# A change to a kernel

A Trainium2 kernel in raw Bass. Each change is traced through the code before it is run; then its result is given, and at the end why.

## The inputs

From the reference program:

~~~python
kernel_name = 'mk_hybrid_d2_jaxref_r4_2a8d07'
~~~

The reference program's inputs, by name, type and shape:

~~~text
L0_attn_a_x: float32 [2, 2048, 256]
L0_attn_a_W_in: float32 [256, 512]
L0_attn_a_W_xproj: float32 [256, 128]
L0_attn_a_W_dt: float32 [64, 256]
L0_attn_a_b_dt: float32 [256]
L0_attn_a_W_out: float32 [256, 256]
L0_attn_a_b_out: float32 [256]
L0_attn_a_W_res: float32 [256, 32]
L0_attn_a_A_log: float32 [16]
L0_attn_b_attn_W: float32 [256, 512]
L0_attn_b_attn_b: float32 [512]
L0_attn_b_freq_W: float32 [512, 64]
L0_attn_b_freq_b: float32 [64]
L0_attn_b_out_W: float32 [128, 256]
L0_attn_b_out_b: float32 [256]
L0_attn_b_proj_W: float32 [256, 256]
L0_attn_b_proj_b: float32 [256]
L0_attn_b_identity: float32 [256]
L0_ffn_slot_init: float32 [64, 256]
L0_ffn_w1: float32 [512, 128]
L0_ffn_b1: float32 [128]
L0_ffn_w2: float32 [128, 64]
L0_ffn_b2: float32 [64]
L0_ffn_tau: float32 [1]
L0_ffn_Wih: float32 [768, 256]
L0_ffn_Whh: float32 [768, 256]
L0_ffn_bih: float32 [768]
L0_ffn_bhh: float32 [768]
L0_ffn_wq: float32 [256, 64]
L0_ffn_bq: float32 [64]
L0_ffn_wk: float32 [256, 64]
L0_ffn_bk: float32 [64]
L0_ffn_wv: float32 [256, 256]
L0_ffn_bv: float32 [256]
L0_ffn_ln_g: float32 [256]
L0_ffn_ln_b: float32 [256]
L0_ffn_wvp: float32 [256, 256]
L0_ffn_bvp: float32 [256]
L0_ffn_wo: float32 [256, 256]
L0_ffn_bo: float32 [256]
L1_attn_a_W_in: float32 [1024, 256]
L1_attn_a_conv_w: float32 [512, 4]
L1_attn_a_conv_b: float32 [512]
L1_attn_a_k_ssm: float32 [512, 1024]
L1_attn_a_D_skip: float32 [512]
L1_attn_a_W_out: float32 [256, 512]
L1_attn_b_Wq: float32 [256, 256]
L1_attn_b_Wk: float32 [256, 256]
L1_attn_b_Wv: float32 [256, 256]
L1_attn_b_Wo: float32 [256, 256]
L1_ffn_W1: float32 [1024, 256]
L1_ffn_b1: float32 [1024]
L1_ffn_W2: float32 [256, 1024]
L1_ffn_b2: float32 [256]
~~~

## The kernel

This version passes the check below. Parts that the changes do not touch are left out, as marked.

~~~python
import numpy as np
from contextlib import ExitStack
import concourse.bass as bass
from concourse import mybir
F32 = mybir.dt.float32
I32 = mybir.dt.int32
ACT = mybir.ActivationFunctionType
ALU = mybir.AluOpType
AX = mybir.AxisListType
P = 128
B, T, D = 2, 2048, 256
NT = B * T // P
TB = T // P
# ... lines 14 to 31 left out
    def sem(self, name):
        self.sems.append(self.nc.alloc_semaphore(f"{self.name}_{name}"))
        return self.sems[-1]
# ... lines 35 to 59 left out
def layernorm_phase(nc, env, name, natural=None, measured=False):
    G, QT = 4, 8
    GROUPS, QUARTERS = NT // G, NT // QT
# ... lines 63 to 135 left out
                            last = nc.tensor.transpose(tp[g % 2][k][:, (t % G) * P:(t % G + 1) * P], xn[:, t, k * P:(k + 1) * P], env["ident"][:, :])
                    last.then_inc(tp_done, 1)
N, R = 16, 64
E = 4
J = D // E
CS = 32
# ... lines 142 to 146 left out
def scan_inputs_phase(nc, env):
    ins, xnT, table, gate = env["ins"], env["xnT"], env["table"], env["gate"]
# ... lines 149 to 151 left out
    with Phase(nc, "prep") as ph:
# ... lines 153 to 180 left out
        silu_done, gate_done = ph.sem("silu_done"), ph.sem("gate_done")
        r_done, r_copied, dt_done = ph.sem("r_done"), ph.sem("r_copied"), ph.sem("dt_done")
        abs_done, exp_done, log_done = ph.sem("abs_done"), ph.sem("exp_done"), ph.sem("log_done")
# ... lines 184 to 187 left out
        with nc.Block() as block:
# ... lines 189 to 220 left out
            def _(pe):
# ... lines 222 to 224 left out
                with pe.Fori(0, TURNS) as i:
# ... lines 226 to 244 left out
                    for b in range(B):
                        for q in range(6):
                            dst = (p_t0[b * N * E:(b + 1) * N * E, q, :] if q < 4 else p_t1[b * N * E:(b + 1) * N * E, q - 4, :])
# ... lines 248 to 336 left out
DVE_STEP = ["c0", "c1", "w0", "w1", "sq0", "sq1", "r2", "n2", "bx0", "bx1", "uw0", "uw1", "h0", "h1", "nh", "hp", "dot", "dl", "F", "s", "V"]
ACT_STEP = ["al", "l", "M", "ln2", "E", "rsq", "L1", "R", "th2", "l2", "mag", "lnh", "nsq", "lm", "lnn", "ru", "rs", "cm"]
PE_STEP = ["carrier", "y"]
STEPS = {"dve": (DVE_STEP, "h0"), "act": (ACT_STEP, "l2"), "pe": (PE_STEP, "carrier")}
def scan_phase(nc, env):
    ins, table, gate, gated = env["ins"], env["table"], env["gate"], env["xnT"]
    scratch = env["scratch"]
    NCH, CHUNKS = T // CS, 8
# ... lines 345 to 350 left out
    with Phase(nc, "scan") as ph:
# ... lines 352 to 390 left out
        with nc.Block() as block:
            @block.sync
            def _(sp):
# ... lines 394 to 399 left out
                def load(par, t0):
                    for b in range(B):
                        for e in range(E):
                            src = scratch[b, bass.ds(t0, CS), e * 2 * J:(e + 1) * 2 * J].unsqueeze(0).to_broadcast([N, CS, 2 * J])
                            dst = step_in[b * N * E + e:(b + 1) * N * E:E, par, :, :, :].rearrange("p t f j -> p t (f j)")
# ... lines 405 to 536 left out
            def _(dve):
# ... lines 538 to 585 left out
                with dve.Fori(0, NCH // CHUNKS) as i:
                    for q in range(CHUNKS):
# ... lines 588 to 591 left out
                        for k in range(CS):
# ... lines 593 to 608 left out
                            if k == CS - 1:
                                dve.wait_ge(dma_in[nxt], (i * (CHUNKS // 2) + (q + 1) // 2 + 1) * (DMAS * 16))
# ... lines 611 to 625 left out
def scan_output_phase(nc, env):
    ins, x, gated, stats = env["ins"], env["x"], env["xnT"], env["ln_stats"]
    U, BANKS, BT_ = 2, 8, 8
    with Phase(nc, "yout") as ph:
# ... lines 630 to 632 left out
        loaded, biased, o_done, added, measured = (ph.sem(n) for n in ("loaded", "biased", "o_done", "added", "measured"))
        with nc.Block() as block:
# ... lines 635 to 639 left out
            def _(pe):
                pe.wait_ge(loaded, 32)
                for u in range(NT // U):
# ... lines 643 to 649 left out
                    last.then_inc(o_done, 1)
            @block.vector
            def _(dve):
# ... lines 653 to 660 left out
                for u in range(NT // U):
                    dve.wait_ge(o_done, u + 1)
# ... lines 663 to 672 left out
        env["gate"] = ph.sb("gate", [P, 2, B, T])
# ... lines 674 to 676 left out
SLOTS, TOPK = 64, 8
# ... lines 678 to 682 left out
        self.sem, self.names = sem, names.split()
# ... lines 684 to 696 left out
def route_phase(nc, env, name):
    ins, xnT, xn, alphaT = env["ins"], env["xnT"], env["xn"], env["alphaT"]
    G = 4
    with Phase(nc, name) as ph:
# ... lines 701 to 730 left out
        ex_done, picked_done, inv_done, alpha_done = ph.sem("ex_done"), ph.sem("picked_done"), ph.sem("inv_done"), ph.sem("alpha_done")
# ... lines 732 to 735 left out
        with nc.Block() as block:
# ... lines 737 to 760 left out
            def _(pe):
# ... lines 762 to 773 left out
                with pe.Fori(0, turns_a) as i:
# ... lines 775 to 781 left out
                    for s in range(2):
# ... lines 783 to 785 left out
                        for g in range(G):
                            dst = p_l[s][:, g * SLOTS:(g + 1) * SLOTS]
# ... lines 788 to 803 left out
                                last = nc.tensor.transpose(p_t[s][0:SLOTS, g * P:(g + 1) * P], alpha[:, s, g, :], env["ident"][:, :])
# ... lines 805 to 837 left out
            def _(dve):
                chain.after(dve, "abs_tau")
                nc.vector.tensor_scalar(abs_tau[:, :], abs_tau[:, :], 0.1, None, ALU.add).then_inc(inv_done, 1)
                dve.wait_ge(inv_done, 1)
# ... lines 842 to 851 left out
                for b in range(B):
                    with dve.Fori(0, turns_b) as i:
                        for s in range(2):
# ... lines 855 to 869 left out
                            nc.vector.reciprocal(inv[:, s, :], total[:, s, :]).then_inc(inv_done, 1)
                            dve.wait_ge(inv_done, n + 2)
# ... lines 872 to 876 left out
def slot_phase(nc, env, name):
# ... lines 878 to 880 left out
    with Phase(nc, name) as ph:
# ... lines 882 to 886 left out
        mask = ph.sb("mask", [P, P])
# ... lines 888 to 901 left out
        with nc.Block() as block:
            @block.sync
            def _(sp):
# ... lines 905 to 915 left out
                sp.dma_start(mask[:, :], ins["c_slot_mask"]).then_inc(loaded, 16)
# ... lines 917 to 922 left out
                        last = nc.tensor.transpose(dst[:, k * P:(k + 1) * P], src[:, k * P:(k + 1) * P], env["ident"][:, :])
# ... lines 924 to 1008 left out
def expand_phase(nc, env, name):
    ins, x, alphaT, values, stats = env["ins"], env["x"], env["alphaT"], env["slot_values"], env["ln_stats"]
    U, BANKS = 2, 8
    with Phase(nc, name) as ph:
        p_o = [ph.ps(f"p_o{k}", [P, U, D]) for k in range(BANKS)]
        loaded, o_done, added, measured = (ph.sem(n) for n in ("loaded", "o_done", "added", "measured"))
        with nc.Block() as block:
# ... lines 1016 to 1020 left out
            def _(pe):
                pe.wait_ge(loaded, 16 * B)
                for u in range(NT // U):
# ... lines 1024 to 1028 left out
                    last.then_inc(o_done, 1)
            @block.vector
            def _(dve):
# ... lines 1032 to 1035 left out
                for u in range(NT // U):
                    dve.wait_ge(o_done, u + 1)
# ... lines 1038 to 1060 left out
GT = 512
# ... lines 1062 to 1116 left out
                    last = nc.tensor.transpose(p_a[:, k * P:(k + 1) * P], mix[:, k * P:(k + 1) * P], env["ident"][:, :])
# ... lines 1118 to 1165 left out
def mix_levels_phase(nc, env):
    ins, parts, mix, mix_bias, q_out = env["ins"], env["parts"], env["mix"], env["mix_bias"], env["q_out"]
    GP = GT // P
    W = D + 2 * NF
    with Phase(nc, "mix") as ph:
        sel = ph.sb("sel", [P, 2, P])
        g = ph.sb("g", [P, 2, GT])
        turns, off, red, arg, sc = (ph.sb(n, [P, 2, GT]) for n in ("turns", "off", "red", "arg", "sc"))
# ... lines 1174 to 1180 left out
        f_done, g_done, red_done, arg_done, sc_done = (ph.sem(n) for n in ("f_done", "g_done", "red_done", "arg_done", "sc_done"))
        z_done, zb_done, max_done, inv_done, scaled_done = (ph.sem(n) for n in ("z_done", "zb_done", "max_done", "inv_done", "scaled_done"))
        q_done, t_done, parts_done = ph.sem("q_done"), ph.sem("t_done"), ph.sem("parts_done")
        REDUCE = 4
        with nc.Block() as block:
# ... lines 1186 to 1190 left out
            def _(pe):
                def freqs(level, j, m):
# ... lines 1193 to 1196 left out
                    pe.wait_ge(g_done, m + 1)
# ... lines 1198 to 1222 left out
                            last = nc.tensor.transpose(p_t[j % 2][:, k * P:(k + 1) * P], scaled[:, j % 2, k, :], env["ident"][:, :])
                        last.then_inc(t_done, 1)
            @block.scalar
            def _(act):
                def bias(j, m):
                    act.wait_ge(f_done, m + 1)
                    nc.scalar.activation(g[:, j % 2, :], p_f[j % 2][:, :], ACT.Identity, bias=env["freq_bias"][:, 0:1]).then_inc(g_done, 1)
# ... lines 1230 to 1235 left out
                act.sem_inc(g_done, 2)
# ... lines 1237 to 1240 left out
                with act.Fori(0, LEVELS) as level:
                    for j in range(NG):
# ... lines 1243 to 1245 left out
                        act.wait_ge(inv_done, m + 1)
# ... lines 1247 to 1267 left out
            def _(dve):
                def reduce(j, m):
                    s = j % 2
                    dve.wait_ge(g_done, m + 3)
                    nc.vector.tensor_scalar(turns[:, s, :], g[:, s, :], 1.0 / (2.0 * np.pi), ROUND, ALU.mult, ALU.add).then_inc(red_done, 1)
                    dve.wait_ge(red_done, m * REDUCE + 1)
                    nc.vector.tensor_scalar(off[:, s, :], turns[:, s, :], ROUND, -TWO_PI_HI, ALU.subtract, ALU.mult).then_inc(red_done, 1)
                    dve.wait_ge(red_done, m * REDUCE + 2)
                    nc.vector.tensor_tensor(red[:, s, :], g[:, s, :], off[:, s, :], ALU.add).then_inc(red_done, 1)
                    dve.wait_ge(red_done, m * REDUCE + 3)
                    nc.vector.scalar_tensor_tensor(red[:, s, :], off[:, s, :], TWO_PI_LO / TWO_PI_HI, red[:, s, :], ALU.mult, ALU.add).then_inc(red_done, 1)
# ... lines 1279 to 1281 left out
                with dve.Fori(0, LEVELS) as level:
                    for j in range(NG):
# ... lines 1284 to 1295 left out
                        nc.vector.reciprocal(inv[:, s, :], big[:, s, :]).then_inc(inv_done, 1)
                        reduce(j + 2, m + 2)
def mix_output_phase(nc, env):
# ... lines 1299 to 1301 left out
    with Phase(nc, "mix1") as ph:
# ... lines 1303 to 1309 left out
        loaded, biased, v_done, v_copied, q_done, y_done, o_done, added, measured = (
            ph.sem(n) for n in ("loaded", "biased", "v_done", "v_copied", "q_done", "y_done", "o_done", "added", "measured"))
        with nc.Block() as block:
# ... lines 1313 to 1320 left out
            def _(pe):
                pe.wait_ge(loaded, 16 * (3 + KD))
                def outward(u):
                    pe.wait_ge(y_done, (u + 1) * KD)
                    for t in range(U):
# ... lines 1326 to 1330 left out
                        if t % 2:
                            last.then_inc(o_done, 1)
                for u in range(UNITS):
# ... lines 1334 to 1339 left out
                    for c in range(KD):
                        if u:
                            pe.wait_ge(y_done, (u - 1) * KD + c + 1)
                        for t in range(U):
                            last = nc.tensor.matmul(p_q[c][:, t * P:(t + 1) * P], q_out[:, u * U + t, c * P:(c + 1) * P], env["ident"][:, :], start=True, stop=True)
# ... lines 1345 to 1349 left out
            def _(act):
                act.wait_ge(loaded, 16 * (3 + KD))
                for u in range(UNITS):
                    for c in range(KD):
                        act.wait_ge(v_done, u * KD + c + 1)
                        if u >= 2:
                            act.wait_ge(y_done, (u - 2) * KD + c + 1)
                        nc.scalar.activation(vT[:, u % 2, c, :], p_v[c][:, :], ACT.Identity, bias=b_v[:, c:c + 1]).then_inc(v_copied, 1)
            @block.vector
            def _(dve):
# ... lines 1360 to 1363 left out
                def add(u):
                    dve.wait_ge(biased, u + 1)
                    for h in range(2):
                        dve.wait_ge(o_done, u * 2 + h + 1)
# ... lines 1368 to 1373 left out
                for u in range(UNITS):
                    bias(u)
                    for c in range(KD):
                        dve.wait_ge(v_copied, u * KD + c + 1)
                        dve.wait_ge(q_done, u * KD + c + 1)
                        if u >= 2:
                            dve.wait_ge(o_done, (u - 1) * 2)
                        nc.vector.tensor_tensor(yT[:, u % 2, c, :], vT[:, u % 2, c, :], p_q[c][:, :], ALU.mult).then_inc(y_done, 1)
# ... lines 1382 to 1405 left out
def ternary_phase(nc, env, name):
    ins, x, xnT = env["ins"], env["x"], env["xnT"]
    GP = GT // P
    with Phase(nc, name) as ph:
# ... lines 1410 to 1424 left out
        o_done, added, measured = ph.sem("o_done"), ph.sem("added"), ph.sem("measured")
# ... lines 1426 to 1429 left out
        with nc.Block() as block:
# ... lines 1431 to 1438 left out
            def _(pe):
# ... lines 1440 to 1442 left out
                for n in range(NG):
# ... lines 1444 to 1457 left out
                    for f in range(FT):
                        pe.wait_ge(h_low, n * FT + f + 1)
                        for g in range(GP):
# ... lines 1461 to 1463 left out
                            if f == FT - 1:
                                last.then_inc(o_done, 1)
            @block.scalar
            def _(act):
# ... lines 1468 to 1483 left out
                for n in range(NG):
                    for f in range(FT):
# ... lines 1486 to 1490 left out
                        if n and f == 0:
                            act.wait_ge(o_done, n * GP)
# ... lines 1493 to 1502 left out
            def _(dve):
# ... lines 1504 to 1517 left out
                def add(n):
                    for g in range(GP):
                        dve.wait_ge(o_done, n * GP + g + 1)
# ... lines 1521 to 1553 left out
CH = 2 * D
CT = CH // P
TAPS = 4
KT = 1024
NB = 256
# ... lines 1559 to 1564 left out
CU = CT // 2
CW = CU * P
def long_filter_phase(nc, env):
    ins, spectra, forward = env["ins"], env["filter_spectra"], env["forward"]
    with Phase(nc, "filter") as ph:
# ... lines 1570 to 1575 left out
        with nc.Block() as block:
            @block.sync
            def _(sp):
# ... lines 1579 to 1581 left out
                sp.dma_start(env["inverse"][:, :, :, :], ins["c_inverse"]).then_inc(loaded, 16)
# ... lines 1583 to 1595 left out
            def _(act):
                for l in range(KB):
                    for mt in range(2):
                        for c in range(2):
                            q = l * 4 + mt * 2 + c
                            act.wait_ge(k_done, q + 1)
                            nc.scalar.activation(k_spec[:, l, mt, c, :], p_k[q % 8][:, :], ACT.Copy).then_inc(k_copied, 1)
            @block.vector
            def _(dve):
                dve.wait_ge(loaded, 64)
                nc.vector.tensor_tensor(taps[0:1, 0, :], taps[0:1, 0, :], skip[:, :], ALU.add).then_inc(skip_added, 1)
                for l in range(LAGS):
                    dve.wait_ge(k_copied, 4 * min(l + 1, KB))
                    for mt in range(2):
                        for c in range(2):
                            minus = (mt + c) % 2 == 0
                            dst, shifted = (turned if c else spectra[:, :, :, 0, :])[:, l, mt, :], k_spec[:, max(l - 1, 0), mt, 1 - c, :]
                            if l == 0:
                                nc.vector.tensor_copy(dst, k_spec[:, l, mt, c, :]).then_inc(summed, 1)
                            elif l == KB:
                                nc.vector.tensor_scalar(dst, shifted, -1.0 if minus else 1.0, None, ALU.mult).then_inc(summed, 1)
                            else:
                                nc.vector.tensor_tensor(dst, k_spec[:, l, mt, c, :], shifted, ALU.subtract if minus else ALU.add).then_inc(summed, 1)
# ... lines 1619 to 1621 left out
def convolution_phase(nc, env):
    ins, x, xnT = env["ins"], env["x"], env["xnT"]
    G, forward, inverse = env["filter_spectra"], env["forward"], env["inverse"]
# ... lines 1625 to 1627 left out
    with Phase(nc, "conv") as ph:
        w_in = ph.sb("w_in", [P, KD, 2 * CH])
        w_out = ph.sb("w_out", [P, CT, D])
        conv_w, conv_b = ph.sb("conv_w", [P, CT, TAPS]), ph.sb("conv_b", [P, CT])
        zeros = ph.sb("zeros", [P, CU, HALO])
        xT = ph.sb("xT", [P, 2, CU, HALO + NB])
        u = ph.sb("u", [P, CU, NB])
# ... lines 1635 to 1637 left out
        z_spec = ph.sb("z_spec", [P, 2, 2, CW])
        gate = ph.sb("gate", [P, CU, NB])
        p_x, p_i, p_g = (ph.ps(n, [P, CU, NB]) for n in ("p_x", "p_i", "p_g"))
# ... lines 1641 to 1646 left out
        multiplied, z_made = ph.sem("multiplied"), ph.sem("z_made")
        g_done, gate_done, i_done, y_done, o_done, added = (ph.sem(n) for n in ("g_done", "gate_done", "i_done", "y_done", "o_done", "added"))
# ... lines 1649 to 1653 left out
        def ops_before(n):
            return sum(2 * lags(j) - 1 for j in range(n))
        def inside(n):
            return 0 <= n < UNITS
        with nc.Block() as block:
# ... lines 1659 to 1669 left out
            def _(pe):
                pe.wait_ge(loaded, 16 * DMAS)
                def project(n, first, dst):
                    h, b, i = place(n)
                    for ct in range(CU):
                        ch = first + h * CW + ct * P
                        for k in range(KD):
                            last = nc.tensor.matmul(dst[:, ct, :], w_in[:, k, ch:ch + P], xnT[:, k, b * T + i * NB:b * T + (i + 1) * NB],
                                                    start=(k == 0), stop=(k == KD - 1))
                    return last
                for n in range(-2, UNITS + 1):
                    if inside(n - 1):
                        pe.wait_ge(z_made, 2 * n)
                        if n - 1:
                            pe.wait_ge(y_done, n - 1)
                        for ct in range(CU):
                            for mt in range(2):
                                for c in range(2):
                                    last = nc.tensor.matmul(p_i[:, ct, :], z_spec[:, mt, c, ct * P:(ct + 1) * P], inverse[:, mt, c, :],
                                                            start=(mt + c == 0), stop=(mt + c == 2))
                        last.then_inc(i_done, 1)
                        if n - 1:
                            pe.wait_ge(gate_done, n - 1)
                        project(n - 1, CH, p_g).then_inc(g_done, 1)
                    if inside(n + 1):
                        pe.wait_ge(u_done, n + 2)
                        if n + 1:
                            pe.wait_ge(rows_done, n + 1)
                        for ct in range(CU):
                            for t in range(BT):
                                last = nc.tensor.transpose(p_t[:, t, ct * P:(ct + 1) * P], u[:, ct, t * P:(t + 1) * P], env["ident"][:, :])
                        last.then_inc(t_done, 1)
                    if inside(n + 2):
                        if n + 2:
                            pe.wait_ge(x_copied, n + 2)
                        project(n + 2, 0, p_x).then_inc(x_done, 1)
                    if inside(n + 1):
                        pe.wait_ge(rows_done, n + 2)
                        for q in range(2 * FORMS):
                            if n + 1 and q % 2 == 0:
                                pe.wait_ge(f_copied, (n + 1) * BANKS - BANKS + q // 2 + 1)
                            for k in range(BT):
                                last = nc.tensor.matmul(p_f[q // 2][:, q % 2, :], forward[:, k, q // FORMS, q % FORMS, :], rows_u[:, k, :], start=(k == 0), stop=(k == BT - 1))
                            if q % 2:
                                last.then_inc(f_done, 1)
                    if inside(n - 1):
                        pe.wait_ge(y_done, n)
                        if n - 1:
                            pe.wait_ge(added, n - 1)
                        h = place(n - 1)[0]
                        for t in range(BT):
                            for k in range(CU):
                                last = nc.tensor.matmul(p_o[:, t, :], gate[:, k, t * P:(t + 1) * P], w_out[:, h * CU + k, :], start=(k == 0), stop=(k == CU - 1))
                        last.then_inc(o_done, 1)
            @block.scalar
            def _(act):
                nc.scalar.preload_act_table_set(SILU)
                act.wait_ge(loaded, 16 * DMAS)
                act.wait_ge(zeroed, 1)
                for n in range(-2, UNITS + 1):
                    if inside(n + 1):
                        act.wait_ge(filtered, (n + 2) * (CU * HALO))
                        nc.scalar.activation(u[:, :, :], u[:, :, :], ACT.Silu).then_inc(u_done, 1)
                    if inside(n - 1):
                        act.wait_ge(g_done, n)
                        if n - 1:
                            act.wait_ge(o_done, n - 1)
                        nc.scalar.activation(gate[:, :, :], p_g[:, :, :], ACT.Silu).then_inc(gate_done, 1)
                    if inside(n + 1):
                        act.wait_ge(t_done, n + 2)
                        nc.scalar.activation(rows_u[:, :, :], p_t[:, :, :], ACT.Copy).then_inc(rows_done, 1)
                    if inside(n + 2):
                        m = n + 2
                        h, b, i = place(m)
                        if m >= 2:
                            act.wait_ge(filtered, (m - 1) * (CU * HALO))
                        if m:
                            act.wait_ge(x_copied, m)
# ... lines 1748 to 1755 left out
                        for ct in range(CU):
                            c = h * CU + ct
                            nc.scalar.activation(u[:, ct, :], xT[:, m % 2, ct, 0:NB], ACT.Identity, scale=conv_w[:, c, 0:1], bias=conv_b[:, c:c + 1]).then_inc(first_done, 1)
                    if inside(n + 1):
                        slot = place(n + 1)[2] % RING
                        if inside(n):
                            held = [lags(n) - 1 - l for l in range(lags(n)) if (place(n)[2] - l) % RING == slot]
                            read = ops_before(n) + sum(max(2 * idx, 1) for idx in held)
                            if read:
                                act.wait_ge(multiplied, read)
                        for q in range(BANKS):
                            act.wait_ge(f_done, (n + 1) * BANKS + q + 1)
                            nc.scalar.activation(spec[:, slot, :, :, :].rearrange("p m f c -> p (m f) c")[:, 2 * q:2 * q + 2, :], p_f[q][:, :, :], ACT.Copy).then_inc(f_copied, 1)
            @block.vector
            def _(dve):
                dve.wait_ge(loaded, 16 * DMAS)
                def gated(n):
                    dve.wait_ge(i_done, n + 1)
                    dve.wait_ge(gate_done, n + 1)
                    nc.vector.tensor_tensor(gate[:, :, :], p_i[:, :, :], gate[:, :, :], ALU.mult).then_inc(y_done, 1)
                def add(n):
                    h, b, i = place(n)
                    dve.wait_ge(o_done, n + 1)
# ... lines 1779 to 1782 left out
                for n in range(-1, UNITS):
                    if inside(n + 1):
                        m = n + 1
                        h = place(m)[0]
                        for j in range(1, TAPS):
                            for ct in range(CU):
                                c = h * CU + ct
                                if j == 1:
                                    dve.wait_ge(first_done, m * CU + ct + 1)
                                else:
                                    dve.wait_ge(filtered, m * (CU * HALO) + (j - 2) * CU + ct + 1)
                                nc.vector.scalar_tensor_tensor(u[:, ct, :], xT[:, m % 2, ct, j:j + NB], conv_w[:, c, j:j + 1], u[:, ct, :],
                                                               ALU.mult, ALU.add).then_inc(filtered, 1)
                    if inside(n - 2):
                        add(n - 2)
                    if inside(n):
                        h, b, i = place(n)
                        base, count = ops_before(n), lags(n)
                        for idx in range(count):
                            l = count - 1 - idx
                            dve.wait_ge(f_copied, (n - l + 1) * BANKS)
                            if idx == 0 and n:
                                dve.wait_ge(z_made, 2 * n)
                            if base + idx:
                                dve.wait_ge(multiplied, base + max(2 * idx - 1, 0))
                            nc.vector.tensor_tensor((term if idx else total)[:, :, :, :], spec[:, (i - l) % RING, :, :, :], G[:, l, :, :, h * CW:(h + 1) * CW],
                                                    ALU.mult).then_inc(multiplied, 1)
                            if idx:
                                dve.wait_ge(multiplied, base + 2 * idx)
                                nc.vector.tensor_tensor(total[:, :, :, :], total[:, :, :, :], term[:, :, :, :], ALU.add).then_inc(multiplied, 1)
                            if inside(n - 1) and idx == min(2, count - 1):
                                gated(n - 1)
                        dve.wait_ge(multiplied, base + 2 * count - 1)
                        if n:
                            dve.wait_ge(i_done, n)
                        nc.vector.tensor_tensor(z_spec[:, :, 0, :], total[:, :, 0, :], total[:, :, 2, :], ALU.subtract).then_inc(z_made, 1)
                        nc.vector.tensor_tensor(z_spec[:, :, 1, :], total[:, :, 0, :], total[:, :, 1, :], ALU.add).then_inc(z_made, 1)
                add(UNITS - 2)
                gated(UNITS - 1)
                add(UNITS - 1)
def convolution_layer(nc, env):
    layernorm_phase(nc, env, "ln_c", measured=True)
    with Phase(nc, "convolution") as ph:
        env["filter_spectra"] = ph.sb("filter_spectra", [P, LAGS, 2, FORMS, CH])
        env["forward"] = ph.sb("forward", [P, BT, 2, FORMS, P])
        env["inverse"] = ph.sb("inverse", [P, 2, 2, NB])
        long_filter_phase(nc, env)
        convolution_phase(nc, env)
HEADS, HD = 16, 16
THETA = 10000.0
PARTS = 3
HG = 4
GROUPS = B * HEADS // HG
TERMS = [(0, 0), (0, 1), (0, 2), (1, 0), (1, 1), (2, 0)]
ROWS = len(TERMS) * HD
VW = 32
BF16 = mybir.dt.bfloat16
def attention_inputs_phase(nc, env):
    ins, xnT, v, scratch = env["ins"], env["xnT"], env["v"], env["qk_scratch"]
    GP = GT // P
    UNITS = 4
    with Phase(nc, "qkv") as ph:
# ... lines 1845 to 1857 left out
        with nc.Block() as block:
            @block.sync
            def _(sp):
                for n, name in enumerate(names):
# ... lines 1862 to 1866 left out
                for b in range(B):
                    with sp.Fori(0, GB) as i:
                        for u in range(UNITS):
                            m = (b * GB + i) * UNITS + u
                            sp.wait_ge(last_done, m + 1)
                            dst = scratch[u // 2, b, :, u % 2 * P:(u % 2 + 1) * P, bass.ds(i * GT, GT)].rearrange("r p t -> p r t")
                            sp.dma_start(dst, parts[:, u % 2, :, :]).then_inc(stored[u % 2], 16)
# ... lines 1874 to 1934 left out
def attention_phase(nc, env):
    ins, v, out, scratch = env["ins"], env["v"], env["attended"], env["qk_scratch"]
    CHUNKS = T // GT
    GP = GT // P
    UNITS = HG * TB
    STEPS = [(c, kt) for c in range(CHUNKS) for kt in range(GP * (c + 1))]
    STEP_PAIRS = 2 * len(STEPS)
# ... lines 1942 to 1944 left out
    def queries(n):
        c, kt = STEPS[n]
        return GT - max(kt - GP * c, 0) * P
# ... lines 1948 to 1950 left out
    def spread():
        room = sum(queries(n) for n in range(FIRST_STEP, LAST_STEP + 1))
        cost = [piece_width(u) + P for u in range(len(PIECES))]
        found, u, due = {n: [] for n in range(len(STEPS))}, 0, 0.0
        for n in range(FIRST_STEP, LAST_STEP + 1):
            due += queries(n) / room * sum(cost)
            while u < len(PIECES) and (sum(cost[:u]) + cost[u] / 2 < due or n == LAST_STEP):
# ... lines 1958 to 1964 left out
    for it in range(GROUPS):
        for n, (c, kt) in enumerate(STEPS):
            for u in FOUND[n] if it + 1 < GROUPS else []:
                USES[("piece", it + 1, u)] = len(USES)
            if it * CHUNKS + c and kt == 1:
                USES[("turned", it * CHUNKS + c - 1)] = len(USES)
    USES[("turned", GROUPS * CHUNKS - 1)] = len(USES)
    LAST_USE = {m: max(k for use, k in USES.items() if use[:2] == ("piece", m)) for m in range(1, GROUPS)}
    def row_runs(it):
        first = it * HG % SLOTS_QK
        return [(0, HG)] if first + HG <= SLOTS_QK else [(0, SLOTS_QK - first), (SLOTS_QK - first, HG)]
    def rows_in(it):
        return sum(len(row_runs(m)) for m in range(it + 1)) * PARTS * 16
    def slot(it, h):
        return (it * HG + h) % SLOTS_QK
    with Phase(nc, "attn") as ph:
        def half(name, shape):
            return ph.stack.enter_context(nc.sbuf_tensor(f"attn_{name}", shape, BF16))
        qT, kT = half("qT", [ROWS + PARTS, SLOTS_QK, T]), half("kT", [ROWS + PARTS, SLOTS_QK, T])
        ident, mask = half("ident", [P, P]), half("mask", [P, 2, P])
        o_sum = ph.sb("o_sum", [P, GT])
# ... lines 1986 to 1988 left out
        pT = [ph.sb(f"pT{k}", [P, 2, GT]) for k in range(4)]
        top_pieces = ph.sb("top_pieces", [P, UNITS, CHUNKS])
        spare = env["ln_stats"][:, :, :].rearrange("p n s -> p (n s)")
        top, top_rest = spare[:, 0:UNITS], spare[:, UNITS:2 * UNITS]
        top_parts = half("top_parts", [P, PARTS, UNITS])
        top_rows = half("top_rows", [UNITS, PARTS, P])
        inv = ph.sb("inv", [P, GP, HG])
        ps = ph.ps("ps", [P, 8, GT])
        loaded, filled, masked = ph.sem("loaded"), ph.sem("filled"), ph.sem("masked")
        qk_in = [ph.sem(f"qk_in{k}") for k in range(SLOTS_QK)]
        v_in, score_done, top_read, top_done, top_t, top_copied, top_in = (
            ph.sem(n) for n in ("v_in", "score_done", "top_read", "top_done", "top_t", "top_copied", "top_in"))
        s_done, exp_done, pv_done, o_copied, o_t, inv_done = (
            ph.sem(n) for n in ("s_done", "exp_done", "pv_done", "o_copied", "o_t", "inv_done"))
        TOP_BANK, SUM_BANK = 4, 7
        LOADS = 2 * len(TERMS)
        with nc.Block() as block:
            @block.sync
            def _(sp):
                def load(it, h):
                    k, b, first = slot(it, h), it // (GROUPS // B), (it % (GROUPS // B) * HG + h) * HD
                    for w, dst in enumerate((qT, kT)):
                        for n, term in enumerate(TERMS):
                            src = scratch[w, b:b + 1, term[w], first:first + HD, :].rearrange("o d t -> d o t")
                            sp.dma_start(dst[n * HD:(n + 1) * HD, k:k + 1, :], src).then_inc(qk_in[k], 16)
                def move_rows(it):
                    sp.wait_ge(top_copied, it + 1)
                    for r in range(PARTS):
                        for h0, h1 in row_runs(it):
                            dst = qT[ROWS + r:ROWS + r + 1, slot(it, h0):slot(it, h0) + h1 - h0, :].rearrange("o h t -> o (h t)")
                            sp.dma_start(dst, top_rows[h0 * TB:h1 * TB, r, :]).then_inc(top_in, 16)
# ... lines 2020 to 2025 left out
                for it in range(GROUPS - 1):
                    if it:
                        sp.wait_ge(s_done, it * STEP_PAIRS)
                    for h in range(1, HG):
                        if h > 1:
                            sp.wait_ge(s_done, it * STEP_PAIRS + 2 * (FIRST_OF_HEAD[h] - FETCH_AHEAD))
                        load(it + 1, h)
                    if it + 2 < GROUPS:
                        sp.wait_ge(s_done, it * STEP_PAIRS + 2 * (FIRST_OF_HEAD[HG - 1] + FETCH_AHEAD))
                        load(it + 2, 0)
                    move_rows(it + 1)
                sp.wait_ge(top_in, rows_in(GROUPS - 1))
                for k in range(SLOTS_QK):
                    sp.wait_ge(qk_in[k], len(range(k, GROUPS * HG, SLOTS_QK)) * (LOADS * 16))
            @block.gpsimd
            def _(pool):
# ... lines 2042 to 2044 left out
                    nc.gpsimd.memset(vs[s][:, :, :, HD:VW], 0.0).then_inc(filled, 1)
                pool.wait_ge(filled, 3)
                for s in range(2):
                    nc.gpsimd.memset(vs[s][:, :, :, HD:HD + 1], 1.0).then_inc(filled, 1)
                def copy_v(it):
                    b, hg = it // (GROUPS // B), it % (GROUPS // B)
                    src = v[:, b * TB:(b + 1) * TB, hg * (HG * HD):(hg + 1) * (HG * HD)]
                    nc.gpsimd.tensor_copy(vs[it % 2][:, :, :, 0:HD], src.rearrange("p t (h d) -> p t h d", d=HD)).then_inc(v_in, 1)
                copy_v(0)
                copy_v(1)
                for it in range(GROUPS - 2):
                    pool.wait_ge(pv_done, (it + 1) * len(STEPS))
                    copy_v(it + 2)
            @block.tensor
            def _(pe):
                pe.wait_ge(masked, 2)
                def unit(u):
                    h, j = u // TB, u % TB
                    if j == 0:
                        pe.wait_ge(qk_in[h], LOADS * 16)
                    if u >= 2:
                        pe.wait_ge(top_read, u - 1)
                    q = qT[0:ROWS, h, j * P:(j + 1) * P]
                    for n in range(0, (j + 1) * P, GT):
# ... lines 2069 to 2071 left out
                        if diagonal:
                            last = nc.tensor.matmul(place[:, width - P:width], ident[:, :], mask[:, 0, :], start=False, stop=True)
# ... lines 2074 to 2086 left out
                def top_transposed(m):
                    pe.wait_ge(top_done, (m + 1) * 5)
                    for r in range(PARTS):
                        last = nc.tensor.matmul(ps[0:UNITS, TOP_BANK, r * P:(r + 1) * P], top_parts[:, r, :], ident[:, :], start=True, stop=True)
                    last.then_inc(top_t, 1)
                def scores(it, n, pair):
                    c, kt = STEPS[n]
                    off = max(kt - GP * c, 0) * P
                    if it or n:
                        pe.wait_ge(exp_done, it * STEP_PAIRS + 2 * n + pair - 1)
                    for h in (2 * pair, 2 * pair + 1):
                        dst = ps[:, h, :]
                        k = kT[:, slot(it, h), kt * P:(kt + 1) * P]
                        q = qT[:, slot(it, h), c * GT + off:(c + 1) * GT]
                        last = nc.tensor.matmul(dst[:, off:], k, q, start=True, stop=kt < GP * c)
                        if kt >= GP * c:
                            last = nc.tensor.matmul(dst[:, off:off + P], ident[:, :], mask[:, 1, :], start=False, stop=True)
                    last.then_inc(s_done, 1)
                def values(it, n):
                    c, kt = STEPS[n]
                    off, chunk = max(kt - GP * c, 0) * P, it * CHUNKS + c
                    pe.wait_ge(exp_done, it * STEP_PAIRS + 2 * n + 2)
                    if n == 0:
                        pe.wait_ge(v_in, it + 1)
                    if kt == 0 and chunk:
                        pe.wait_ge(o_copied, chunk)
                    for h in range(HG):
                        last = nc.tensor.matmul(ps[h * VW:(h + 1) * VW, SUM_BANK, off:], vs[it % 2][:, kt, h, :], pT[(2 * n + h // 2) % 4][:, h % 2, off:],
                                                start=(kt == 0), stop=(kt == GP * (c + 1) - 1))
                    last.then_inc(pv_done, 1)
                def turned(chunk):
                    pe.wait_ge(o_copied, chunk + 1)
                    place = top_place(("turned", chunk))
                    for g in range(GP):
                        last = nc.tensor.transpose(place[:, g * P:(g + 1) * P], o_sum[:, g * P:(g + 1) * P], env["ident"][:, :])
                    last.then_inc(o_t, 1)
# ... lines 2123 to 2126 left out
                for it in range(GROUPS):
                    pe.wait_ge(top_in, rows_in(it))
                    for n, (c, kt) in enumerate(STEPS):
                        found, chunk = FOUND[n] if it + 1 < GROUPS else [], it * CHUNKS + c
                        places = [[u for k, u in enumerate(found) if 4 * k // len(found) == place] for place in range(4)]
# ... lines 2132 to 2139 left out
                        elif it:
                            values(it - 1, len(STEPS) - 1)
                        for u in places[2] + places[3]:
                            piece(it + 1, u)
                        if chunk and kt == 1:
                            turned(chunk - 1)
                        if n == LAST_STEP + 1 and it + 1 < GROUPS:
                            top_transposed(it + 1)
                values(GROUPS - 1, len(STEPS) - 1)
                turned(GROUPS * CHUNKS - 1)
            @block.scalar
            def _(act):
# ... lines 2152 to 2157 left out
                def copy_sums(chunk):
                    steps = chunk // CHUNKS * len(STEPS) + sum(GP * (k + 1) for k in range(chunk % CHUNKS + 1))
                    act.wait_ge(pv_done, steps)
                    if chunk:
                        act.wait_ge(o_t, chunk)
                    nc.scalar.activation(o_sum[:, :], ps[:, SUM_BANK, :], ACT.Copy).then_inc(o_copied, 1)
                copy_top(0)
                for it in range(GROUPS):
                    for n, (c, kt) in enumerate(STEPS):
                        off, step = max(kt - GP * c, 0) * P, it * len(STEPS) + n
                        for pair in range(2):
                            act.wait_ge(s_done, 2 * step + pair + 1)
                            if step >= 2 and pair == 0:
                                act.wait_ge(pv_done, step - 1)
                            nc.scalar.activation(pT[(2 * n + pair) % 4][:, :, off:], ps[:, 2 * pair:2 * pair + 2, off:], ACT.Exp).then_inc(exp_done, 1)
                        if step and kt == 0:
                            copy_sums(it * CHUNKS + c - 1)
# ... lines 2175 to 2178 left out
            def _(dve):
                dve.wait_ge(loaded, 32)
                nc.vector.tensor_copy(ident[:, :], env["ident"][:, :]).then_inc(masked, 1)
                nc.vector.tensor_copy(mask[:, :, :], mask_in[:, :, :]).then_inc(masked, 1)
# ... lines 2183 to 2212 left out
                def divide(chunk):
# ... lines 2214 to 2218 left out
                    dve.wait_ge(o_t, chunk + 1)
                    nc.vector.reciprocal(inv[:, :, :], turned[:, :, :, HD]).then_inc(inv_done, 1)
                    dve.wait_ge(inv_done, chunk + 1)
                    dst = out[:, b * TB + c * GP:b * TB + (c + 1) * GP, hg * (HG * HD):(hg + 1) * (HG * HD)].rearrange("p g (h d) -> p g h d", d=HD)
                    nc.vector.tensor_tensor(dst, turned[:, :, :, 0:HD], inv[:, :, :].unsqueeze(3).to_broadcast([P, GP, HG, HD]), ALU.mult).then_inc(top_read, 1)
# ... lines 2224 to 2237 left out
def attention_output_phase(nc, env):
    ins, x, y, stats = env["ins"], env["x"], env["attended"], env["ln_stats"]
    U, SLOTS_T = 2, 3
    with Phase(nc, "attn_out") as ph:
# ... lines 2242 to 2245 left out
        loaded, t_done, yt_done, o_done, added, measured = (ph.sem(n) for n in ("loaded", "t_done", "yt_done", "o_done", "added", "measured"))
        UNITS = NT // U
        with nc.Block() as block:
# ... lines 2249 to 2252 left out
            def _(pe):
# ... lines 2254 to 2258 left out
                            last = nc.tensor.matmul(p_t[u % SLOTS_T][:, t, k, :], y[:, u * U + t, k * P:(k + 1) * P], env["ident"][:, :], start=True, stop=True)
# ... lines 2260 to 2263 left out
                for u in range(UNITS):
# ... lines 2265 to 2272 left out
                    last.then_inc(o_done, 1)
            @block.scalar
            def _(act):
                for u in range(UNITS):
                    act.wait_ge(t_done, u + 1)
                    if u >= SLOTS_T:
                        act.wait_ge(o_done, u - SLOTS_T + 1)
                    nc.scalar.activation(yT[:, u % SLOTS_T, :, :, :], p_t[u % SLOTS_T][:, :, :, :], ACT.Copy).then_inc(yt_done, 1)
            @block.vector
            def _(dve):
# ... lines 2283 to 2286 left out
                for u in range(UNITS):
                    dve.wait_ge(o_done, u + 1)
# ... lines 2289 to 2344 left out
def program(nc, env):
    with ExitStack() as stack:
# ... lines 2347 to 2349 left out
        env["scratch"] = nc.dram_tensor("scan_scratch", (B, T + PAD, 2 * D), F32, kind="Internal").ap()
# ... lines 2351 to 2364 left out
~~~

## The check

Each version is built for the chip and then run in the instruction-level simulator with its race detector on. The run must end, and the outputs must be finite and agree with the reference within bounds. A version can fail by a data race, a semaphore race, a deadlock, NaN or inf, wrong values, a read of memory that it has not written, or a refusal by the build. The simulator fills memory that was never written with NaN and refuses most reads of bytes that still belong to an earlier tile.

## Change 1, to the kernel above

~~~diff
--- before.py
+++ after.py
@@ -1973,6 +1973,8 @@
     def row_runs(it):
         first = it * HG % SLOTS_QK
         return [(0, HG)] if first + HG <= SLOTS_QK else [(0, SLOTS_QK - first), (SLOTS_QK - first, HG)]
+    def cleared_by(it, n):
+        return 2 * (it * CHUNKS * GP + sum(kt >= GP * c for c, kt in STEPS[:n + 1]))
     def rows_in(it):
         return sum(len(row_runs(m)) for m in range(it + 1)) * PARTS * 16
     def slot(it, h):
@@ -1998,8 +2000,8 @@
         qk_in = [ph.sem(f"qk_in{k}") for k in range(SLOTS_QK)]
         v_in, score_done, top_read, top_done, top_t, top_copied, top_in = (
             ph.sem(n) for n in ("v_in", "score_done", "top_read", "top_done", "top_t", "top_copied", "top_in"))
-        s_done, exp_done, pv_done, o_copied, o_t, inv_done = (
-            ph.sem(n) for n in ("s_done", "exp_done", "pv_done", "o_copied", "o_t", "inv_done"))
+        s_done, exp_done, later_cleared, pv_done, o_copied, o_t, inv_done = (
+            ph.sem(n) for n in ("s_done", "exp_done", "later_cleared", "pv_done", "o_copied", "o_t", "inv_done"))
         TOP_BANK, SUM_BANK = 4, 7
         LOADS = 2 * len(TERMS)
         with nc.Block() as block:
@@ -2052,9 +2054,18 @@
                     nc.gpsimd.tensor_copy(vs[it % 2][:, :, :, 0:HD], src.rearrange("p t (h d) -> p t h d", d=HD)).then_inc(v_in, 1)
                 copy_v(0)
                 copy_v(1)
-                for it in range(GROUPS - 2):
-                    pool.wait_ge(pv_done, (it + 1) * len(STEPS))
-                    copy_v(it + 2)
+                for it in range(GROUPS):
+                    if it >= 2:
+                        pool.wait_ge(pv_done, (it - 1) * len(STEPS))
+                        copy_v(it)
+                    for n, (c, kt) in enumerate(STEPS):
+                        if kt >= GP * c:
+                            off = (kt - GP * c) * P
+                            for pair in range(2):
+                                pool.wait_ge(exp_done, it * STEP_PAIRS + 2 * n + pair + 1)
+                                block = pT[(2 * n + pair) % 4][:, :, off:off + P]
+                                nc.gpsimd.affine_select(out=block, in_=block, pattern=[[0, 2], [1, P]], compare_op=ALU.is_ge, fill=0.0,
+                                                        base=0, channel_multiplier=-1).then_inc(later_cleared, 1)
             @block.tensor
             def _(pe):
                 pe.wait_ge(masked, 2)
@@ -2098,14 +2109,14 @@
                         dst = ps[:, h, :]
                         k = kT[:, slot(it, h), kt * P:(kt + 1) * P]
                         q = qT[:, slot(it, h), c * GT + off:(c + 1) * GT]
-                        last = nc.tensor.matmul(dst[:, off:], k, q, start=True, stop=kt < GP * c)
-                        if kt >= GP * c:
-                            last = nc.tensor.matmul(dst[:, off:off + P], ident[:, :], mask[:, 1, :], start=False, stop=True)
+                        last = nc.tensor.matmul(dst[:, off:], k, q, start=True, stop=True)
                     last.then_inc(s_done, 1)
                 def values(it, n):
                     c, kt = STEPS[n]
                     off, chunk = max(kt - GP * c, 0) * P, it * CHUNKS + c
                     pe.wait_ge(exp_done, it * STEP_PAIRS + 2 * n + 2)
+                    if kt >= GP * c:
+                        pe.wait_ge(later_cleared, cleared_by(it, n))
                     if n == 0:
                         pe.wait_ge(v_in, it + 1)
                     if kt == 0 and chunk:
~~~

### Trace

**1. The hunks.**
- `cleared_by(it, n)` is a new count over `STEPS`, `CHUNKS` and `GP`.
- The semaphore tuple gains `later_cleared`, with its string in the same position.
- The GpSimd program's value-copy loop is widened to all `GROUPS`. It now also runs `affine_select` in place on blocks of `pT`, incrementing `later_cleared`.
- `scores` loses the masking matmul on diagonal steps, and its one matmul gets `stop=True`. This touches PSUM banks `ps[:, h, :]`, h = 0..3.
- `values` waits on `later_cleared` on diagonal steps.

**2. The numbers.** T = 2048 and GT = 512, so CHUNKS = 4 and GP = 4. STEPS has 4+8+12+16 = 40 entries, so STEP_PAIRS = 80. GROUPS = 2·16/4 = 8. Each chunk has 4 diagonal steps (kt = 4c..4c+3), so a group has 16. Those are n = 0..3, 8..11, 20..23 and 36..39.

**3. Does `cleared_by` agree with the increments?** GpSimd makes 2 increments per diagonal step.
- it=0, n=0: 2·(0+1) = 2, the two pairs of step 0.
- it=0, n=3: 8. At n=8 the count is 10, since steps 4 to 7 add nothing.
- it=3, n=20: 2·(48+9) = 114. GpSimd has made 96 in three groups, 16 from chunks 0 and 1, and 2 now, which is 114.
- it=7, n=39: 2·(112+16) = 256, which equals the total of 8·32.

Only GpSimd raises this semaphore. Each increment rides on its own instruction, and the Trainium skill says that instruction completes only when all eight cores have finished their writes, with each core strictly FIFO. No other increment can meet a wait early.

**4. Is the mask the right way round?** `matmul(dst[:, off:], k, q)` puts keys on partitions and queries on the free dimension. Partition p is key kt·128+p. Column off+j is query c·512+(kt−4c)·128+j = kt·128+j. The select's value is 0 + (−1)·p + 0·pair + 1·j, tested with `is_ge`. Entries with j ≥ p stay and the rest become 0.0, so the diagonal j = p is kept. That is causal. Pattern `[[0, 2], [1, P]]` has the counts of the block [P, 2, P]. For c=0, kt=3, off = 384 and the block is 384:512, the last 128 columns, inside GT. Columns beyond off+P are later queries and need no mask. Columns below off are not read, because `values` reads `off:` too.

**5. Is the operand legal for GpSimd?** `pT` comes from `ph.sb`, so it is in SBUF, and PSUM is not touched. Dim 0 is all 128 partitions, and the later dims step within a row. The operation is elementwise in place, so each core reads and writes its own 16 partitions and the hazard of one core reading another's output does not arise. The Trainium skill does not describe this select instruction's argument rules, so a small risk of a build refusal remains.

**6. Does the new local `block` break the decorators?** `block = pT[...]` is assigned inside `def _(pool)`, so it is local to that function. `@block.tensor` and the later decorators use the enclosing name, which stays the Block object.

**7. Who writes the block before GpSimd reads it?** The ScalarE `Exp` on `pT[(2 * n + pair) % 4][:, :, off:]` does. GpSimd waits for `exp_done` ≥ it·80+2n+pair+1. For it=0, n=0, pair=0 that is 1, the first exp. For it=1, n=8, pair=1 it is 98, and that exp is number 80+16+1+1 = 98. The write is complete before the read.

**8. Can the matmul in `values` read before the clear?** Step 0 waits for `exp_done` 2 and `later_cleared` 2. Step 4 is full, and GpSimd never touches its tiles at that step. Step 39 of group 0 is issued in group 1 as `values(it - 1, len(STEPS) - 1)` and waits for 32, which covers both of its pairs. Ordered.

**9. Can a later exp overwrite a tile under GpSimd?** Step 2 uses slots 0 and 1, as step 0 did. ScalarE waits for `pv_done` ≥ step−1 = 1 on pair 0. That increment comes from `values(0, 0)`, which itself waited for `later_cleared` 2. Pair 1 follows on the same queue. Step 10 waits for `pv_done` 9, meaning step 8's values, which waited for 10. Across groups, 40 steps × 2 is a multiple of 4, so global step 40 reuses step 38's slots. It waits for `pv_done` 39, and that values call waited for the clear. Every diagonal clear therefore precedes its slot's next exp.

**10. Does the value copy keep its ordering?** Before, `copy_v(2)` waited for 40. Now it=2 waits for (2−1)·40 = 40, and it=7 waits for 240, where the old loop at it=5 also had 240. Buffer `vs[it % 2]` was last read by group it−2, whose 40 steps end exactly at that count. Total copies are still 8.

**11. Deadlock?** GpSimd at group 2 first finishes group 1's clears, which need only group 1's exps. Those need the scores, and `pv_done` from values two steps back. Group 1's values need `v_in` 2, given before the loop, and clears that are already behind in the GpSimd order. `copy_v(2)` then needs `pv_done` 40, which the PE reaches early in group 1. `values(2, 0)` needs `v_in` 3 and a clear of step 0 of group 2. Both come from GpSimd in that order, and the clear's exp waits on no group 2 values. No cycle appears. Lines 2132 to 2139, which place `scores` and most `values`, are left out. The visible wrap-around call and the ScalarE waits fit values issued a step behind scores.

**12. PSUM.** The remaining matmul has `start=True`, so it overwrites the columns it writes. Exp reads exactly `off:`. The bank is reused only after the unchanged `exp_done` wait. `mask[:, 1, :]` is now unread but still written. `mask[:, 0, :]` still serves the top pieces, and `masked` still reaches 2.

**13. Can unmasked future scores overflow exp?** The subtracted top appears to be the causal maximum, since pieces run only to (j+1)·P with a masked diagonal. A future key can therefore exceed it and give exp above 1. Inf in fp32 would need an excess near 88. With heads of 16 terms on a normalised input such a gap looks unlikely, though the weights' scale is not printed. The fill is a selection, so a large finite value becomes exactly 0 before the sums, and both the value columns and the ones column see zero.

**14. Weighing.** No fault is certain. What remains possible is exp overflow on the way and a builder rule for the select. The riskiest new access is GpSimd's in-place write of `pT` between exp and the values matmul. It is closed by `pe.wait_ge(later_cleared, cleared_by(it, n))`, together with ScalarE's `pv_done` wait. The forecast is that the version passes.

Verdict before the run: it passes the check (chance of passing: 86 in 100).

### Result

The version produced NaN or inf.

~~~text
NonfiniteError: dt.float32@attn_ps_set:[[4096, 128], [1, 1024]]_acted has 172 nonfinite elements, 0.1312255859375%
~~~

## Trying a fix

Step 13 named it: unmasked future scores overflow `Exp`. The 4096 is the row of `ps`; 1024 is two heads times 512, so `off` is 0, a chunk's first diagonal step. The 172 values became nonfinite before `affine_select` ran. Scores need a cap at 0.

~~~diff
--- before.py
+++ after.py
@@ -2001,6 +2001,6 @@
         v_in, score_done, top_read, top_done, top_t, top_copied, top_in = (
             ph.sem(n) for n in ("v_in", "score_done", "top_read", "top_done", "top_t", "top_copied", "top_in"))
-        s_done, exp_done, later_cleared, pv_done, o_copied, o_t, inv_done = (
-            ph.sem(n) for n in ("s_done", "exp_done", "later_cleared", "pv_done", "o_copied", "o_t", "inv_done"))
+        s_done, capped, exp_done, later_cleared, pv_done, o_copied, o_t, inv_done = (
+            ph.sem(n) for n in ("s_done", "capped", "exp_done", "later_cleared", "pv_done", "o_copied", "o_t", "inv_done"))
         TOP_BANK, SUM_BANK = 4, 7
         LOADS = 2 * len(TERMS)
@@ -2181,5 +2181,9 @@
                             if step >= 2 and pair == 0:
                                 act.wait_ge(pv_done, step - 1)
-                            nc.scalar.activation(pT[(2 * n + pair) % 4][:, :, off:], ps[:, 2 * pair:2 * pair + 2, off:], ACT.Exp).then_inc(exp_done, 1)
+                            score = ps[:, 2 * pair:2 * pair + 2, off:]
+                            if kt >= GP * c:
+                                nc.scalar.activation(score, score, ACT.Relu, scale=-1.0).then_inc(capped, 1)
+                                act.wait_ge(capped, cleared_by(it, n) - 1 + pair)
+                            nc.scalar.activation(pT[(2 * n + pair) % 4][:, :, off:], score, ACT.Exp, scale=-1.0 if kt >= GP * c else 1.0).then_inc(exp_done, 1)
                         if step and kt == 0:
                             copy_sums(it * CHUNKS + c - 1)
~~~

On diagonal steps `Relu` of the negated score followed by `Exp` with scale -1 gives exp(min(score, 0)), at most 1, so overflow is closed. Allowed scores should be at most 0 up to rounding, since the top is subtracted. `capped` orders the in-place write before `Exp` and ends at 256; `exp_done` still guards the banks. The risk is a top, built in left-out lines, that is not the causal maximum. Chance of passing: 87 in 100.

The patched version passed the check.

The run confirms the cap: the patched version, not run on a chip, passes with both clearing after `Exp` and the dropped masking matmul kept. It does not prove that 0 is the needed cap. "so `off` is 0, a chunk's first diagonal step" is too quick: full steps have `off` 0 too, and the change picks out the diagonal one. The patch cures the fault, at the price of a second ScalarE pass and a wait on each diagonal pair.

## Why change 1 failed

The deciding rule, that an activation's result may not be nonfinite even on the way, comes from the message. Before the change, `mask[:, 1, :]` was added to the scores in PSUM, so `Exp` met future keys already masked, while the subtracted top, likely the causal maximum, bounded the others.

A chip's fp32 overflows too, but the inf would be harmless if the select truly replaces it with 0.0; not run.

The trace in hindsight. Step 13 reached the right place and closed it on a guess, calling the gap "unlikely" because heads have 16 terms and the input is normalised. Nothing printed bounds the query and key weights, so neither fact bounds the score.

The kernel's own design pointed the other way. It computes a top for each query, splits it into `PARTS` bf16 pieces and feeds them through `qT[ROWS + r:ROWS + r + 1, ...]`, likely to shift scores before `Exp`. By the step's own reading that top covers causal keys only, so removing the mask took future keys out of its protection. The patched version puts a bound back by capping the diagonal scores at 0.

That a large finite value becomes exactly 0 says nothing of an intermediate inf, which the check rejects. Step 14 listed the overflow as possible, yet the forecast gave it little weight. The counts in steps 3, 7, 9 and 10 hold on recount; they concern ordering, which was not the fault.

To carry over. When a causal mask moves from before the exponential to after it, check that the subtracted maximum covers the entries now unmasked. If it does not, require a known bound on the shifted scores, or cap them before the exponential at a value that no kept score exceeds, since clearing the result later does not prevent an inf on the way.
